# A change to a kernel

A Trainium2 kernel in raw Bass. Each change is traced through the code before it is run; then its result is given, and at the end why.

## The inputs

From the reference program:

~~~python
kernel_name = 'mk_macaron_d2_jaxref_r8_2ab22f'
~~~

The reference program's inputs, by name, type and shape:

~~~text
L0_attn_x: float32 [8, 512, 128]
L0_attn_norm_in_g: float32 [128]
L0_attn_norm_in_b: float32 [128]
L0_attn_Wqkv: float32 [6, 384, 128]
L0_attn_bqkv: float32 [6, 384]
L0_attn_Wo: float32 [6, 128, 128]
L0_attn_bo: float32 [6, 128]
L0_attn_ln1_g: float32 [6, 128]
L0_attn_ln1_b: float32 [6, 128]
L0_attn_ln2_g: float32 [6, 128]
L0_attn_ln2_b: float32 [6, 128]
L0_attn_W1: float32 [6, 512, 128]
L0_attn_b1: float32 [6, 512]
L0_attn_W2: float32 [6, 128, 512]
L0_attn_b2: float32 [6, 128]
L0_ffn_gate_w: float32 [128, 8]
L0_ffn_w1: float32 [8, 128, 512]
L0_ffn_b1: float32 [8, 512]
L0_ffn_w2: float32 [8, 512, 128]
L0_ffn_b2: float32 [8, 128]
L1_attn_Wq: float32 [128, 128]
L1_attn_Wk: float32 [128, 128]
L1_attn_Wv: float32 [128, 128]
L1_attn_Wf1: float32 [128, 8]
L1_attn_Wf2: float32 [8, 128]
L1_attn_Wg: float32 [128, 16]
L1_attn_Wo1: float32 [128, 8]
L1_attn_Wo2: float32 [8, 128]
L1_attn_ln_w: float32 [128]
L1_attn_Wout: float32 [128, 128]
L1_ffn_ln1_g: float32 [128]
L1_ffn_ln1_b: float32 [128]
L1_ffn_ln2_g: float32 [128]
L1_ffn_ln2_b: float32 [128]
L1_ffn_Wq: float32 [128, 128]
L1_ffn_bq: float32 [128]
L1_ffn_Wk: float32 [128, 128]
L1_ffn_bk: float32 [128]
L1_ffn_Wv: float32 [128, 128]
L1_ffn_bv: float32 [128]
L1_ffn_Wo: float32 [128, 128]
L1_ffn_bo: float32 [128]
L1_ffn_Wr: float32 [128, 8]
L1_ffn_br: float32 [8]
L1_ffn_e_w1: float32 [8, 128, 512]
L1_ffn_e_b1: float32 [8, 512]
L1_ffn_e_w2: float32 [8, 512, 128]
L1_ffn_e_b2: float32 [8, 128]
~~~

## The kernel

This version passes the check below. Parts that the changes do not touch are left out, as marked.

~~~python
from contextlib import ExitStack
import numpy as np
import concourse.bass as bass
from concourse import mybir
F32 = mybir.dt.float32
BF16 = mybir.dt.bfloat16
I32 = mybir.dt.int32
U32 = mybir.dt.uint32
ALU = mybir.AluOpType
ACT = mybir.ActivationFunctionType
AX_X = mybir.AxisListType.X
P = 128
BATCHES, TOKENS = 8, 512
TPB = TOKENS // P
TILES = BATCHES * TPB
# ... lines 16 to 19 left out
EXPERTS = 8
# ... lines 21 to 23 left out
NO_SCORE = 3e38
# ... lines 25 to 29 left out
START = 1
# ... lines 31 to 40 left out
        self.eng, self.sem = eng, sem
    def add(self, ins):
        ins.then_inc(self.sem, 1)
        self.n += 1
# ... lines 45 to 76 left out
class AttentionPhase:
    def __init__(self, sem, tag, src):
        self.src = src
        both = (0, 1)
        self.scored = [ScoreItem(i, vs, KPAD, P * (i + 1)) for i, vs in
                       ((3, (0,)), (3, (1,)), (2, (0,)), (2, (1,)), (1, both), (0, both))]
        self.turned = [TurnedItem(j, vs, P * j, TOKENS - P * j) for j, vs in
# ... lines 84 to 110 left out
class LayerPipeline:
    STAGES, UNITS, ITEMS, LEAD, LAG, SLOTS = LAYERS * BATCHES, 2 * LAYERS * BATCHES, TPB, 5, 2, 3
    D_BANKS, A_BANKS, SUMS = (0, 1, 2, 3), (4, 5, 7), 6
    def __init__(self, sem):
        both = (0, 1)
        self.scored = [ScoreItem(0, both, 0, KPAD + P, True)] + \
            [ScoreItem(i, both, KPAD + P * (i - 1), 2 * P) for i in range(1, TPB)]
        self.turned = [TurnedItem(j, both, P * j, min(2 * P, TOKENS - P * j)) for j in range(TPB)]
# ... lines 119 to 130 left out
        for use in self.first_projections():
# ... lines 132 to 161 left out
        at, uses = (r, i, half), []
# ... lines 163 to 186 left out
    def d_bank(self, *use):
        return self.D_BANKS[self.D[use] % len(self.D_BANKS)]
    def a_bank(self, *use):
        return self.A_BANKS[self.A[use] % len(self.A_BANKS)]
    def values_at(self, u, i):
# ... lines 192 to 198 stand in the diff
        self.T_ev = sem(tag + "T_ev")
        self.up_done = sem(tag + "up_done")
# ... lines 201 to 212 stand in the diff
class RoutedPhase:
    RING = 8
    GROUPS = SLOTS // TPB
    MOVES = GROUPS // 2
    CONSTANTS = 7
    def __init__(self, sem):
# ... lines 219 to 227 left out
        self.T_ev = sem("s_T_ev")
# ... lines 229 to 234 left out
    def tile(self, use, j):
        return SLOTS * use + j
    def group(self, use, g):
        return self.GROUPS * use + g
# ... lines 239 to 250 left out
class RecurrencePhase:
    GROUPS, CHUNK, BANKS, BY_ACT = BATCHES, P, (4, 6), ("rows", "small", "f", "gate")
    QUERIES = TOKENS - SEEN
    def __init__(self, sem):
# ... lines 255 to 268 left out
        self.step = sem("r_step")
# ... lines 270 to 280 left out
        self.y_done = sem("r_y_done")
        self.x_done = sem("r_x_done")
        self.z_ev = sem("r_z_ev")
        self.use, self.consumed, counts = {}, [], [0, 0]
        for g in range(self.GROUPS):
# ... lines 286 to 304 left out
def build(nc, d, out):
    ctx = ExitStack()
    with ctx:
        def sb(name, shape, dt=F32):
            return ctx.enter_context(nc.sbuf_tensor(name, shape, dt))
        def sem(name):
            return ctx.enter_context(nc.semaphore(name))
        ps = ctx.enter_context(nc.psum_tensor("ps", [P, 8, 512], F32))
        X = sb("X", [P, TILES, P])
# ... lines 314 to 333 left out
        ident = sb("ident", [P, P])
        mask_win = sb("mask_win", [P, 2 * P], BF16)
        mask_win0 = sb("mask_win0", [P, KPAD + P], BF16)
        mask_cau = sb("mask_cau", [P, TOKENS], BF16)
# ... lines 338 to 348 left out
        zero = sb("zero", [P, P])
        ones = sb("ones", [P, P])
        rt = [sb(f"rt{i}", [P, TILES, EXPERTS]) for i in range(4)]
        C = sb("C", [P, TILES, EXPERTS])
# ... lines 353 to 363 left out
        at = [0]
        def take(*shape):
            n = int(np.prod(shape))
            v = arena[:, at[0]:at[0] + n]
            at[0] += n
            assert at[0] <= 34048
            if len(shape) == 2:
                v = v.rearrange("p (a b) -> p a b", b=shape[1])
            if len(shape) == 3:
                v = v.rearrange("p (a b c) -> p a b c", b=shape[1], c=shape[2])
            return v
        A = take(TILES, P)
        H = take(TILES, P)
        Q = [[take(2, TOKENS) for _ in range(2)] for _ in range(2)]
        K = [[take(KPAD + TOKENS) for _ in range(2)] for _ in range(2)]
        Vx = [take(TPB, HEADS * 32) for _ in range(2)]
        PT = [take(4 * 512) for _ in range(2)]
        On, ODs = [None, None], [None, None]
        On[0], ODs[0] = take(TPB, P), take(TOKENS)
        spare = at[0]
        On[1], ODs[1] = take(TPB, P), take(TOKENS)
        at[0] += 16
        Nm = [take(TPB, P) for _ in range(2)]
# ... lines 387 to 391 left out
        zT = [take(TPB * P) for _ in range(2)]
        hid = [take(512) for _ in range(2)]
        rows_at = at[0]
        zs = [take(TPB, P) for _ in range(2)]
        Cs = [take(TPB, EXPERTS) for _ in range(2)]
        cT = [take(TPB * P) for _ in range(2)]
# ... lines 398 to 400 left out
        at[0] = TILES * P
        aws, arows, fw1s, fw2s, frows, wqks = ([aw[:], take(4, P)], [arow[:], take(4, P)], [fw1[:], take(HID)],
                                               [fw2[:], take(CHUNKS, P)], [frow[:], take(3, P)], [wqk, take(4, P)])
        hids = hid + [take(512) for _ in range(2)]
        assert at[0] <= 2 * TILES * P
        at[0] = rows_at
        PTs = PT + [take(4 * 512)]
        at[0] = spare
        junk0 = take(8, KPAD + P)
        nbos, nb2s = ([sb(f"{n}{q}", [P, 1]) for q in range(2)] for n in ("nbo", "nb2"))
        at[0] = 2 * TILES * P
# ... lines 412 to 415 left out
        assert at[0] <= 2 * TILES * P + 2 * 2 * 2 * TOKENS + 2 * 2 * (KPAD + TOKENS)
        Y = w1.rearrange("p e (t k) -> p (e t) k", k=P)
        slot_of = C[:, 0:TPB, :].rearrange("p a b -> p (a b)").bitcast(U32)
        at[0] = 2 * TILES * P
        before = take(P)
# ... lines 421 to 430 left out
        at[0] = 0
        HT = take(TILES * P)
        KW = [take(CH, 2, HD) for _ in range(2)]
        assert at[0] == 2 * TILES * P
        HR = [z.rearrange("p (i k) -> p i k", k=P) for z in zT]
        at[0] = 2 * TILES * P
        UA = [take(CH, 2, HD) for _ in range(2)][::-1]
        KD, FD, VD = (take(HD, CH) for _ in range(3))
        QD = {2: take(HD, 3 * CH - (TOKENS - SEEN)), 3: take(HD, CH)}
        KT = take(CH, HD)
        FT, VT = ([take(CH, HD) for _ in range(2)] for _ in range(2))
        stk, stv, stq, stf = (take(TOKENS) for _ in range(4))
# ... lines 443 to 448 left out
        OQ = take(STEP_RING, HD, HD)
        GATE = take(BATCHES, OUT)
        assert at[0] <= rows_at - 2 * TPB * P - 2 * 512
        at[0] = rows_at
        zR, small = take(TOKENS), take(TOKENS)
# ... lines 454 to 459 stand in the diff
        at[0] = 0
        OF = take(BATCHES, SEEN)
        at[0] = 2 * TILES * P + 2 * CH * HD
        EX = take(BATCHES, TOKENS)
        assert at[0] <= 2 * TILES * P + 4 * CH * HD + 3 * HD * CH
        chunks = TOKENS // CH
# ... lines 466 to 485 left out
        moe = ExpertPhase(sem, "m_")
# ... lines 487 to 494 left out
        yb_done = sem("yb_done")
        yb_ev = sem("yb_ev")
# ... lines 497 to 500 left out
        def gate(eng):
            eng.sem_inc(sink, 1)
# ... lines 503 to 525 left out
        def _(sp):
# ... lines 527 to 547 left out
            def load_first_biases(a):
                with nc.allow_non_contiguous_dma(reason="small bias columns"):
# ... lines 550 to 554 left out
            load(X[:], d["x"].rearrange("b (i p) f -> p (b i) f", p=P))
# ... lines 556 to 563 left out
            sp.dma_start(xs.rearrange("(j p) f -> p j f", p=P), zero[:].unsqueeze(1).broadcast_to([P, SLOTS, P]))\
# ... lines 565 to 570 left out
            def routed_experts(use):
# ... lines 572 to 581 left out
                def results(k):
                    sp.wait_ge(S1.y_ev, S1.group(use, 2 * k + 2))
# ... lines 584 to 651 left out
            for g in range(R.GROUPS):
# ... lines 653 to 660 left out
            for b in range(BATCHES):
                sp.wait_ge(moe.acc_done, moe.result(1, b, EXPERTS - 1) + 2 + START)
                sp.dma_start(out.rearrange("b (i p) f -> p b i f", p=P)[:, b], X[:, TPB * b:TPB * (b + 1), :])\
# ... lines 664 to 666 left out
        def _(pool):
# ... lines 668 to 687 left out
            pool.memset(ident[:], 0.0).then_inc(const_ready, 1)
# ... lines 689 to 691 left out
            pool.memset(zero[:], 0.0).then_inc(const_ready, 1)
# ... lines 693 to 854 left out
            for s in (cau.od_ev, cau.shared_ev):
                pool.sem_inc(s, START)
            pool.sem_inc(cau.max_done, MAX_START)
            pool.sem_inc(cau.exp_done, EXP_START)
            pool.sem_inc(cau.pv_done, PV_START)
            for s in (moe.T_done, moe.T_ev, moe.gelu_done, moe.acc_done):
                pool.sem_inc(s, START)
            pool.sem_inc(yb_ev, START)
# ... lines 863 to 873 left out
            def recurrent_experts():
# ... lines 875 to 881 left out
                for c in range(R.GROUPS // 2):
# ... lines 883 to 886 left out
                    pool.sem_inc(R.rn_ready, 1)
# ... lines 888 to 890 left out
                pool.wait_ge(R.kt_ready, R.GROUPS // 2)
                pool.wait_ge(R.step, R.CHUNK * (R.GROUPS // 2 - 1) + 1)
# ... lines 893 to 910 left out
        def _(pe):
# ... lines 912 to 915 left out
            def layers():
# ... lines 917 to 951 left out
                def project_values(n):
                    bank = ring_a("v", n)
                    for i in range(TPB):
                        m = pe.matmul(ps[:, bank, i * P:(i + 1) * P], zT[0][:, i * P:(i + 1) * P],
                                      aws[n // BATCHES % 2][:, 2, :], start=(i == 0), stop=(i == TPB - 1),
                                      skip_group_check=True)
# ... lines 958 to 1014 left out
                def turned_score(m, k):
# ... lines 1016 to 1021 left out
                    for h in range(2):
                        lo, hi = 64 * h, min(64 * h + 192, t.w)
                        m = pe.matmul(out[64 * h:64 * h + 64, :, lo:hi], K[p][r][rows, t.k0 + lo:t.k0 + lo + 64],
                                      Q[p][r][rows, 0:2, t.q0 + lo:t.q0 + hi], start=True, stop=True,
                                      skip_group_check=True)
# ... lines 1027 to 1116 left out
            def attention(S, u0, m0):
                def bank7(use):
                    pe.wait_ge(S.shared_ev, use + START)
# ... lines 1120 to 1135 left out
                def project_values(p, use):
                    bank7(use)
                    for i in range(TPB):
                        m = pe.matmul(ps[:, 7, i * P:(i + 1) * P], zT[p][:, i * P:(i + 1) * P],
                                      aw[:, 2, :], start=(i == 0), stop=(i == TPB - 1),
                                      skip_group_check=True)
# ... lines 1142 to 1148 left out
                def sums_turned(b, r, use):
                    bank7(use)
                    pe.wait_ge(S.od_ev, S.unit(u0, b, r) + 1 + START)
                    for i in range(TPB):
                        m = pe.transpose(ps[:, 7, i * P:(i + 1) * P], ODs[r][:, i * P:(i + 1) * P], ident[:])
# ... lines 1154 to 1157 left out
                def project_out(use):
                    bank7(use)
                    for i in range(TPB):
                        m = pe.matmul(ps[:, 7, i * P:(i + 1) * P], OT[:, i, :], aw[:, 3, :],
                                      start=(i == 0), stop=(i == TPB - 1), skip_group_check=True)
# ... lines 1163 to 1182 left out
                def score(b, p, r, i, g, v):
# ... lines 1184 to 1188 left out
                    m = pe.matmul(ps[:, g, s.at(v):s.at(v) + s.kw], Q[p][r][rows, v, s.tile * P:(s.tile + 1) * P],
                                  K[p][r][rows, s.k0:s.k0 + s.kw], start=True, stop=True, skip_group_check=True)
                    if v == s.vs[-1]:
                        m.then_inc(S.s_done, 1)
                def turned_score(b, p, r, i, k):
# ... lines 1194 to 1198 left out
                    pe.matmul(ps[:, 4 + k % 2, 0:w].rearrange("p (v q) -> p v q", q=t.w),
                              K[p][r][rows, t.k0:t.k0 + P],
                              Q[p][r][rows, t.vs[0]:t.vs[-1] + 1, t.q0:t.q0 + t.w],
                              start=True, stop=True, skip_group_check=True).then_inc(S.t_done, 1)
# ... lines 1203 to 1214 left out
                def values(b, p, r, i):
                    t = S.turned[i]
                    pe.wait_ge(S.mask_done, S.item(u0, b, r, i) + 1)
                    if i == 0:
                        pe.wait_ge(S.od_ev, S.unit(u0, b, r) + START)
                    nv = len(t.vs)
                    for j, v in enumerate(t.vs):
                        for k, g in enumerate(T_ORDER):
                            at = 32 * (8 * r + 2 * g + v) - SLOT * v
                            m = pe.matmul(ps[32 * g:32 * g + 32, 6, t.q0:t.q0 + t.w], Vx[p][:, t.block, at:at + 32],
                                          PT[i % 2][:, (nv * k + j) * t.w:(nv * k + j + 1) * t.w],
                                          start=(i == 0 and j == 0),
                                          stop=True, skip_group_check=True)
                    m.then_inc(S.pv_done, 1)
                def stage(b, p, first=False, last=False):
                    for ph in range(2):
# ... lines 1231 to 1240 left out
                        for i in range(S.items):
                            if i == 0:
                                if ahead:
                                    pe.wait_ge(S.shared_ev, keys + 1 + START)
                                pe.wait_ge(S.shared_ev, max0 + 1 + START)
                            if i == 1:
                                pe.wait_ge(S.shared_ev, max1 + 1 + START)
# ... lines 1248 to 1262 left out
                for r in range(2):
                    if r == 0:
                        pe.wait_ge(S.shared_ev, use("zT") + 1 + START)
# ... lines 1266 to 1280 left out
                pe.wait_ge(S.shared_ev, use("wo") + 1 + START)
            def expert_pre(v0):
# ... lines 1283 to 1286 left out
                def logits(b):
                    pe.wait_ge(pT_ev, v0 + b + 1)
                    for t in range(TPB * b, TPB * (b + 1)):
                        m = pe.matmul(ps[:, 6, t * EXPERTS:(t + 1) * EXPERTS],
                                      rows(b)[:, t % TPB * P:(t % TPB + 1) * P], gate_w[:],
                                      start=(t == 0), stop=(t == TILES - 1), skip_group_check=True)
# ... lines 1293 to 1309 left out
            def routed_experts(use):
                def turn(g):
                    n = S1.group(use, g)
                    pe.wait_ge(S1.x_in[g // 2], 16 * (use + 1))
                    if n >= 2:
                        pe.wait_ge(S1.T_ev, n - 1)
                    turn_rows(5 + g % 2, XS[:, TPB * g:TPB * (g + 1), :], S1.T_done)
                def up(j):
                    n, g = S1.tile(use, j), j // TPB
                    pe.wait_ge(S1.T_ev, S1.group(use, g) + 1)
# ... lines 1320 to 1322 left out
                    for c in range(CHUNKS):
                        m = pe.matmul(ps[:, n % 3, c * P:(c + 1) * P], w1[:, j % S1.RING, c * P:(c + 1) * P],
                                      zT[g % 2][:, j % TPB * P:(j % TPB + 1) * P], start=(c == 0),
                                      stop=(c == CHUNKS - 1), skip_group_check=True)
                    m.then_inc(S1.up_done, 1)
                def down(j):
                    n, g, i = S1.tile(use, j), j // TPB, j % TPB
                    if i == 0 and S1.group(use, g) >= 2:
                        pe.wait_ge(S1.y_ev, S1.group(use, g) - 1)
                    pe.wait_ge(S1.gelu_done, n + 1)
                    y = ps[:, 3 + g % 2, i * P:(i + 1) * P]
                    for c in range(CHUNKS):
                        pe.matmul(y, hid[n % 2][:, c * P:(c + 1) * P], w2[:, j % S1.RING, c, :],
                                  start=(i == 0 and c == 0), stop=False, skip_group_check=True)
                    pe.matmul(y, owner[0:EXPERTS, j:j + 1].broadcast_to([EXPERTS, P]), eb2[:], start=False,
                              stop=True, skip_group_check=True).then_inc(S1.down_done, 1)
# ... lines 1339 to 1341 left out
                for j in range(SLOTS):
# ... lines 1343 to 1345 left out
                    if j % TPB == TPB - 1 and j // TPB + 2 < S1.GROUPS:
# ... lines 1347 to 1353 left out
            layers()
            barrier(pe, PH_LAYERS)
            expert_pre(BATCHES)
            barrier(pe, PH_MOE2)
            routed_experts(1)
            def dense(use):
# ... lines 1360 to 1376 stand in the diff
                    return HT.rearrange("p (b j t) -> p j b t", j=TPB, t=P)[:, g // 2, TPB * (g % 2):TPB * (g % 2 + 1)]
                def up(g, e, c):
                    pe.wait_ge(S.gelu_done, S.result(use, g, e) * CHUNKS + c + START)
                    out = ps[:, c % 2, :]
                    pe.matmul(out if use else out.rearrange("p (i t) -> p i t", t=P), E1(e)[:, c * P:(c + 1) * P],
                              rows(g), start=True, stop=True).then_inc(S.up_done, 1)
                def down(g, e, c):
                    pe.wait_ge(S.gelu_done, S.result(use, g, e) * CHUNKS + c + 2 + START)
                    if c == 0:
                        pe.wait_ge(S.acc_done, S.result(use, g, e) + START)
                    for i in range(TPB):
                        m = pe.matmul(ps[:, 2 + e % 2, i * P:(i + 1) * P], hid[c % 2][:, i * P:(i + 1) * P],
                                      E2(e)[:, c, :], start=(c == 0 and i == 0), stop=(c == CHUNKS - 1),
                                      skip_group_check=True)
                    if c == CHUNKS - 1:
                        m.then_inc(S.y_done, 1)
# ... lines 1393 to 1400 left out
                def project(g):
                    turned = bank(g, "rows")
                    pe.wait_ge(R.h_ready, g + 1)
                    for i in range(TPB):
                        m = pe.transpose(turned[:, i * P:(i + 1) * P], HR[g % 2][:, i, :], ident[:])
                    m.then_inc(R.p_done, 1)
                    first, n, _ = R.gated(g)
                    out = bank(g, "small")
                    consumed(g, "rows")
                    pe.matmul(out[0:8, :], fw1[:, 0:8], zR, start=True, stop=True, skip_group_check=True)
                    pe.matmul(out[32:32 + HEADS, :], fw1[:, 16:32], zR, start=True, stop=True, skip_group_check=True)
                    pe.matmul(out[64:72, 0:TPB * n].rearrange("p (i t) -> p i t", t=n), fw1[:, 8:16],
                              zR.rearrange("p (i t) -> p i t", i=TPB)[:, :, first::3], start=True, stop=True,
                              skip_group_check=True).then_inc(R.p_done, 1)
# ... lines 1415 to 1424 left out
                for g in range(S.GROUPS):
                    beside = use == 0 and g % 2
                    for s, (e, c) in enumerate(order):
# ... lines 1428 to 1431 left out
                            biases(g)
                        if s == 20 and g + 1 < S.GROUPS:
                            turn(g + 1)
                        if s == 15 and beside:
                            project(g - 1)
                        if s:
# ... lines 1438 to 1445 stand in the diff
            attention(cau, 0, 0)
            expert_pre(2 * BATCHES)
            dense(0)
            pe.wait_ge(R.w_ready, 1)
            pe.matmul(ps[:, 0, 0:P], ones[:], pos[:, 3, :], start=True, stop=True).then_inc(R.c_done, 1)
            barrier(pe, PH_REC)
            def gated_rows(b):
                if b >= 4:
                    pe.wait_ge(R.rows_var, b - 3)
                for i in range(TPB):
                    m = pe.transpose(ps[:, b % 4, i * P:(i + 1) * P], EX[:, b, i * P:(i + 1) * P], ident[:])
                m.then_inc(R.t_done, 1)
            def gated_out(b):
# ... lines 1459 to 1462 left out
                for i in range(TPB):
                    m = pe.matmul(ps[:, 4 + b % 4, i * P:(i + 1) * P], EX[:, b, i * P:(i + 1) * P], pos[:, 3, :],
                                  start=(i == 0), stop=(i == TPB - 1), skip_group_check=True)
                m.then_inc(R.y_done, 1)
# ... lines 1467 to 1477 left out
        def _(act):
            chain = Chain(act, a_chain)
            copy, exp, gelu, sigmoid = ACT.Copy, ACT.Exp, ACT.Gelu, ACT.Sigmoid
            act.sem_inc(moe.gelu_done, 1)
            def layers():
# ... lines 1483 to 1485 left out
                def rows_turned(n):
# ... lines 1487 to 1489 left out
                    act.activation(zT[0], bank, ACT.Identity, bias=nbos[n // BATCHES % 2][:]).then_inc(L.a_ev, 1)
                def queries(n, r):
                    bank = written("q", n, r)
                    for v in range(2):
                        m = act.activation(Q[n % 2][r][:, v, :], bank, ACT.Identity,
                                           bias=qbs[n // BATCHES % 2][:, r, v:v + 1], scale=hmv[:, v:v + 1])
                    m.then_inc(L.a_ev, 1)
                def keys(n, r):
                    bank = written("k", n, r)
                    k, bias = K[n % 2][r], colks[n // BATCHES % 2][:, r:r + 1]
                    if n % BATCHES < 2:
                        act.activation(k[:, 0:KPAD], zero[:, 0:KPAD], ACT.Identity, bias=bias)
                    act.activation(k[:, KPAD:], bank, ACT.Identity, bias=bias).then_inc(L.a_ev, 1)
                def values(n):
                    bank = written("v", n)
                    act.activation(Vx[n % 2].rearrange("p i (h k) -> p i h k", k=32)[:, :, :, 0:HD],
                                   bank.rearrange("p (i h k) -> p i h k", h=HEADS, k=HD), copy).then_inc(L.a_ev, 1)
                def heads_turned(s):
                    bank = written("oT", s)
                    act.activation(OT.rearrange("p a b -> p (a b)"), bank, ACT.Identity,
                                   bias=bvcs[s // BATCHES % 2][:]).then_inc(L.a_ev, 1)
                def ff_rows_turned(s):
                    bank = written("zT2", s)
                    act.wait_ge(L.rows_ready, 2 * (s // BATCHES) + 1)
                    act.activation(zT[1], bank, ACT.Identity, bias=nb2s[s // BATCHES % 2][:]).then_inc(L.a_ev, 1)
                def hidden(s, c):
                    bank = written("up", s, c)
                    act.activation(hids[c], bank, gelu, bias=fcols[s // BATCHES % 2][:, c:c + 1]).then_inc(L.a_ev, 1)
                def probs(m, k):
# ... lines 1519 to 1522 left out
                    act.activation(PTs[m % L.SLOTS][:, k * w:(k + 1) * w], bank[:, 0:w], exp, scale=-1.0)\
                        .then_inc(L.a_ev, 1)
                def pad_probs(u):
                    act.wait_ge(L.pad_ready, u + 1)
                    act.activation(pad_e[:, u // 2 % 2, u % 2, 0, :], pad_d[:, u % 2, :], exp, scale=-1.0)
                def sums(u):
# ... lines 1529 to 1531 left out
                    act.activation(ODs[0], ps[:, L.SUMS, :], copy).then_inc(L.od_ev, 1)
                def apply(kind, s):
                    act.wait_ge(L.rstd_ready, L.norm[kind, s] + 1)
                    for i in range(TPB):
                        t = TPB * (s % BATCHES) + i
                        m = act.activation(A[:, t, :], A[:, t, :], ACT.Identity, bias=r1[:, t:t + 1],
                                           scale=rstd[:, t:t + 1])
# ... lines 1539 to 1581 left out
            def attention(S, u0, m0):
                def written(use):
                    act.wait_ge(S.shared_done, use + 1)
                def rows_turned(p, use):
                    written(use)
                    act.activation(zT[p], ps[:, 7, :], copy).then_inc(S.shared_ev, 1)
                def queries(p, r, use):
                    written(use)
                    for v in range(2):
                        m = act.activation(Q[p][r][:, v, :], ps[:, 7, :], ACT.Identity, bias=qb[:, r, v:v + 1],
                                           scale=hmv[:, v:v + 1])
                    m.then_inc(S.shared_ev, 1)
                def keys(p, r, use):
                    written(use)
                    act.activation(K[p][r][:, KPAD:], ps[:, 7, :], ACT.Identity, bias=colk[:, r:r + 1])\
                        .then_inc(S.shared_ev, 1)
                def values(p, use):
                    written(use)
                    act.activation(Vx[p].rearrange("p i (h k) -> p i h k", k=32)[:, :, :, 0:HD],
                                   ps[:, 7, :].rearrange("p (i h k) -> p i h k", h=HEADS, k=HD), copy)\
                        .then_inc(S.shared_ev, 1)
                def heads_turned(use):
                    written(use)
                    act.activation(OT.rearrange("p a b -> p (a b)"), ps[:, 7, :], copy).then_inc(S.shared_ev, 1)
# ... lines 1606 to 1616 left out
                def probs(b, r, i, k):
# ... lines 1618 to 1623 left out
                    act.activation(PT[i % 2][:, k * w:(k + 1) * w], ps[:, 4 + k % 2, 0:w], exp, scale=-1.0)\
                        .then_inc(S.exp_done, 1)
                def sums(b, r):
                    act.wait_ge(S.pv_done, S.item(u0, b, r, S.items) + PV_START)
                    act.activation(ODs[r], ps[:, 6, :], copy).then_inc(S.od_ev, 1)
# ... lines 1629 to 1642 left out
                act.wait_ge(S.shared_ev, m0 + 1 + START)
# ... lines 1644 to 1654 left out
            def expert_pre(v0):
                for b in range(BATCHES):
                    act.wait_ge(pT_done, v0 + b + 1)
                    to = zT[b % 2] if v0 < 2 * BATCHES else HT[:, TPB * P * b:TPB * P * (b + 1)]
                    act.activation(to, ps[:, 5 + 2 * (b % 2), :], copy).then_inc(pT_ev, 1)
                act.wait_ge(d_ready, v0 // BATCHES + 1)
                act.activation(rt[1][:], rt[0][:], exp).then_inc(e_ready, 1)
            def routed_experts(use):
                def turned(g):
                    n = S1.group(use, g)
# ... lines 1665 to 1667 left out
                    act.activation(zT[g % 2], ps[:, 5 + g % 2, :], copy).then_inc(S1.T_ev, 1)
                def hidden(j):
# ... lines 1670 to 1673 left out
                    for c in range(CHUNKS):
                        at = slice(c * P, (c + 1) * P)
                        m = act.activation(hid[n % 2][:, at], ps[:, n % 3, at], gelu, bias=b1s[:, j, c:c + 1])
# ... lines 1677 to 1679 left out
                for j in range(SLOTS):
                    hidden(j)
                    if j % TPB == TPB - 1 and j // TPB + 2 < S1.GROUPS:
# ... lines 1683 to 1691 left out
            expert_pre(BATCHES)
            barrier(act, PH_MOE2)
            act.wait_ge(S1.routed, 2)
            routed_experts(1)
            def dense(use):
# ... lines 1697 to 1703 stand in the diff
                        n = TPB * g + i
                        m = act.activation(HR[g % 2][:, i, :], X[:, moe.tile(0, g, i), :], ACT.Identity,
                                           bias=r1[:, n:n + 1], scale=rstd[:, n:n + 1])
                    m.then_inc(R.h_ready, 1)
                def written(g, name):
                    act.wait_ge(R.p_done, R.use[g, name] + 1)
                    return ps[:, R.bank(g, name), :]
                def projected(g):
                    act.activation(zR, written(g, "rows"), copy).then_inc(R.pa_ev, 1)
# ... lines 1713 to 1716 left out
                    act.activation(small[0:8, :], low[0:8, :], copy)
                    act.activation(small[64:72, 0:TPB * n], low[64:72, 0:TPB * n], copy)
# ... lines 1719 to 1727 left out
                def by_time(c):
                    act.wait_ge(R.k_in, 128 * (c + 1))
                    if c:
                        act.wait_ge(R.pre_done, c)
                    if c >= 2:
                        act.wait_ge(R.step, R.CHUNK * (c - 1) + 1)
                    for dst, src in ((KT, KD), (FT[c % 2], FD), (VT[c % 2], VD)):
                        m = act.activation(dst, src.rearrange("p k t -> p t k"), copy)
                    m.then_inc(R.kt_ready, 1)
                if use == 0:
                    act.wait_ge(loaded, LAST_LOADED)
                for g in range(S.GROUPS):
                    beside = use == 0 and g % 2
                    for e in range(EXPERTS):
                        for c in range(CHUNKS):
                            act.wait_ge(S.up_done, S.result(use, g, e) * CHUNKS + c + 1)
                            act.activation(hid[c % 2], ps[:, c % 2, :], gelu, bias=B1(e)[:, c:c + 1])\
                                .then_inc(S.gelu_done, 1)
                            if (e, c) == (1, 3) and g == 0:
                                turn(g)
                            if (e, c) == (5, 0) and g + 1 < S.GROUPS:
                                turn(g + 1)
                            if (e, c) == (2, 3) and beside:
# ... lines 1751 to 1760 stand in the diff
            act.wait_ge(R.c_done, 1)
            act.activation(shift, ps[:, 0, 0:P], copy, scale=float(P)).then_inc(R.c_ready, 1)
            barrier(act, PH_REC)
            act.wait_ge(R.rows_rstd, 2)
            for b in range(2, BATCHES):
                act.wait_ge(R.y_done, b + 1)
                for i in range(TPB):
                    t = TPB * b + i
                    m = act.activation(A[:, t, :], ps[:, 4 + b % 4, i * P:(i + 1) * P], ACT.Identity,
                                       bias=zero[:, 0:1], scale=rstd[:, t:t + 1])
# ... lines 1771 to 1775 left out
        def _(dve):
            chain = Chain(dve, v_chain)
            norms = Tally()
            dve.sem_inc(moe.acc_done, 1)
# ... lines 1780 to 1804 left out
            def layers():
# ... lines 1806 to 1827 left out
                def maxima(m, g):
# ... lines 1829 to 1832 left out
                    for v in s.vs:
# ... lines 1834 to 1836 left out
                        x = dve.tensor_tensor_reduce(out=seen, in0=bank[:, s.at(v):s.at(v) + s.kw], in1=mask,
                                                     scale=1.0, scalar=NO_SCORE, op0=ALU.add, op1=ALU.min,
# ... lines 1839 to 1877 left out
                def shared(u, i, half):
                    for _, name, n, *r in L.shared(u, i, half):
# ... lines 1880 to 1894 left out
                for u in range(L.UNITS + 5):
# ... lines 1896 to 1904 left out
                    if r:
                        for _, name, n, *c in L.feed_forward(s):
# ... lines 1907 to 1910 left out
            def attention(S, u0, m0):
# ... lines 1912 to 1925 left out
                def project_out(b, use):
# ... lines 1927 to 1930 left out
                    dve.wait_ge(S.shared_ev, use + 1 + START)
# ... lines 1932 to 1958 left out
                def post_share(b):
                    chain.link(dve.scalar_tensor_tensor(out=tiles(X, b), in0=tiles(A, b), scalar=0.5,
                                                        in1=tiles(X, b), op0=ALU.mult, op1=ALU.add))
# ... lines 1962 to 1975 left out
                def maxima(b, r, i, g):
# ... lines 1977 to 1980 left out
                    for v in s.vs:
                        at = SLOT * (2 * g + v) + HD
                        m = dve.tensor_tensor_reduce(out=junk[:, g, s.at(v):s.at(v) + s.kw],
                                                     in0=ps[:, g, s.at(v):s.at(v) + s.kw], in1=mask,
                                                     scale=1.0, scalar=NO_SCORE, op0=ALU.add, op1=ALU.min,
# ... lines 1986 to 2013 left out
                for step in posts.values():
                    step(b)
# ... lines 2016 to 2056 left out
            def routed_experts(use):
                for g in range(S1.GROUPS):
# ... lines 2059 to 2061 left out
            def entry_stats(b):
                norm_stats(lambda t: X[:, TPB * b + t, :], TPB, TPB * b, E.var_ready)
            def summed(use, b):
                dve.wait_ge(S1.g_in[b], 16 * TPB * (use + 1))
                for t in range(TPB * b, TPB * (b + 1)):
                    chain.add(dve.scalar_tensor_tensor(out=X[:, t, :], in0=Y[:, t, :], scalar=r1[:, t:t + 1],
                                                       in1=X[:, t, :], op0=ALU.mult, op1=ALU.add))
                chain.join()
                entry_stats(b)
            def centred(b):
                if b < 2:
                    dve.wait_ge(R.x_done, b + 1)
                else:
                    dve.wait_ge(R.z_ev, b - 1)
                    chain.link(dve.tensor_tensor(tiles(X, b), tiles(A, b), tiles(X, b), ALU.add))
                for t in range(TPB * b, TPB * (b + 1)):
                    chain.add(dve.scalar_tensor_tensor(out=X[:, t, :], in0=shift, scalar=r1[:, t:t + 1],
                                                       in1=X[:, t, :], op0=ALU.mult, op1=ALU.add))
                chain.join()
                entry_stats(b)
            def scaled(dst, b, by):
                for t in range(TPB * b, TPB * (b + 1)):
                    chain.add(dve.tensor_scalar(dst[:, t, :], X[:, t, :], mv[:, t, 0:1], by[:, t:t + 1],
                                                ALU.subtract, ALU.mult))
            def normed(use, b):
                dve.wait_ge(E.rstd_ready, E.roots(use, b))
                if use:
                    scaled(A, b, rstd)
                dst, g, shift = (H, arow[:, 2, :], row(arow[:, 3, :])) if use else (A, crow[:, 0, :], pos[:])
                scaled(dst, b, r2)
# ... lines 2092 to 2109 left out
            def expert_pre(v0, first):
                use = v0 // BATCHES
                top1 = use < 2
                if top1:
                    if not first:
                        chain.link(dve.tensor_tensor(X[:], X[:], A, ALU.add))
                    norm_stats(lambda t: X[:, t, :], TILES)
                    norm_wait()
                    for b in range(BATCHES):
                        t0 = TPB * b
                        norm_apply(lambda t: H[:, t0 + t, :], lambda t: X[:, t0 + t, :], TPB, t0)
# ... lines 2121 to 2156 left out
                dve.tensor_tensor(C[:], rt[3][:], wide(r1), ALU.mult).then_inc(moe.c_ready, 1)
# ... lines 2158 to 2176 left out
            def add(use, g, e):
                S, n = moe, moe.result(use, g, e)
                if (g, e) == (0, 0):
                    dve.wait_ge(S.c_ready, use + 1)
                dve.wait_ge(S.y_done, n + 1)
                dve.wait_ge(S.acc_done, n + 1 + START)
                for i in range(TPB):
                    t = S.tile(use, g, i)
                    m = dve.scalar_tensor_tensor(
                        out=X[:, t, :], in0=ps[:, 2 + e % 2, i * P:(i + 1) * P],
# ... lines 2187 to 2199 stand in the diff
                    dve.wait_ge(S.acc_done, (g + 1) * EXPERTS + 1 + START)
                    norm_stats(lambda i: X[:, moe.tile(0, g, i), :], TPB, TPB * g, R.var_ready)
                def silu(g):
                    n = R.stored(g) - len(R.names(g)) + len(R.BY_ACT)
                    for name, to in (("k", stk), ("v", stv), ("q", stq)):
                        if name in R.names(g):
# ... lines 2206 to 2226 left out
                    chain.link(dve.tensor_reduce(C1, KT, AX_X, ALU.add))
                    chain.link(dve.tensor_tensor(KT, av, wide(C1), ALU.mult))
                    chain.link(dve.tensor_tensor(ua, ua, KT, ALU.add))
                    dve.engine_nop().then_inc(R.pre_done, 1)
                def beside(c, at):
# ... lines 2232 to 2252 stand in the diff
                    return dve.tensor_tensor(KV[:, t % 2], VT[q][:, at].unsqueeze(2).broadcast_to([P, HD, HD]),
                                             KW[q][:, at, 0, :].unsqueeze(1).broadcast_to([P, HD, HD]), ALU.mult)
                for e in range(EXPERTS):
                    add(0, 0, e)
                stats_of(0)
                for e in range(EXPERTS):
# ... lines 2259 to 2264 left out
                dve.memset(SH[:, STEP_RING - 1], 0.0).then_inc(R.step, 1)
                for t in range(TOKENS):
# ... lines 2267 to 2273 left out
                    dve.wait_ge(R.step, t + 1)
# ... lines 2275 to 2294 left out
                    dve.tensor_reduce(new.rearrange("p v k -> p (v k)"), MJ, AX_X, ALU.add).then_inc(R.step, 1)
                    if t >= R.QUERIES and j == STEP_RING - 1:
# ... lines 2297 to 2301 left out
                        dve.wait_ge(R.step, t + 2)
# ... lines 2303 to 2306 left out
                    beside(c, at)
# ... lines 2308 to 2319 left out
            for b in range(2):
                dve.wait_ge(R.rows_rstd, 1)
                dve.wait_ge(R.y_done, b + 1)
                for i in range(TPB):
                    t = TPB * b + i
                    m = dve.scalar_tensor_tensor(out=X[:, t, :], in0=ps[:, 4 + b % 4, i * P:(i + 1) * P],
                                                 scalar=rstd[:, t:t + 1], in1=X[:, t, :], op0=ALU.mult, op1=ALU.add)
# ... lines 2327 to 2330 left out
            for g in range(moe.GROUPS):
                for e in range(EXPERTS):
                    add(1, g, e)
def newton(eng, chain, y, w, t):
    chain.link(eng.tensor_scalar(y.bitcast(I32), w.bitcast(I32), -0.5, MAGIC, ALU.mult, ALU.add))
    for _ in range(3):
# ... lines 2337 to 2340 left out
def _lay_out(x):
# ... lines 2342 to 2366 left out
    where = np.arange(TOKENS, dtype=np.float32)[:, None]
# ... lines 2368 to 2373 left out
def kernel(**inputs):
# ... lines 2375 to 2380 left out
    out = nc.dram_tensor("out_0_dram", (BATCHES, TOKENS, P), F32, kind="ExternalOutput").ap()
# ... lines 2382 to 2384 left out
~~~

## The check

Each version is built for the chip and then run in the instruction-level simulator with its race detector on. The run must end, and the outputs must be finite and agree with the reference within bounds. A version can fail by a data race, a semaphore race, a deadlock, NaN or inf, wrong values, a read of memory that it has not written, or a refusal by the build. The simulator fills memory that was never written with NaN and refuses most reads of bytes that still belong to an earlier tile.

## Change 1, to the kernel above

~~~diff
--- before.py
+++ after.py
@@ -192,7 +192,7 @@
         m = self.ITEMS * u + i - self.LAG
         return m if 0 <= m < self.ITEMS * self.UNITS else None
 class ExpertPhase:
-    GROUPS = BATCHES
+    GROUPS, FIRST_SCALED = BATCHES, 2
     def __init__(self, sem, tag):
         self.c_ready = sem(tag + "c_ready")
         self.T_done = sem(tag + "T_done")
@@ -201,12 +201,17 @@
         self.gelu_done = sem(tag + "gelu_done")
         self.y_done = sem(tag + "y_done")
         self.acc_done = sem(tag + "acc_done")
+        self.add_done = sem(tag + "add_done")
     def tile(self, use, g, i):
         return TPB * g + i if use else TPB * (TPB * (g % 2) + i) + g // 2
     def step(self, use):
         return 1 if use else TPB
     def group(self, use, g):
         return self.GROUPS * use + g
+    def scaled(self, use, g):
+        return use == 0 and g >= self.FIRST_SCALED
+    def addition(self, g, e):
+        return (g - self.FIRST_SCALED) * EXPERTS + e
     def result(self, use, g, e):
         return self.group(use, g) * EXPERTS + e
 SLOTS = TILES + EXPERTS
@@ -454,6 +459,7 @@
         shift = zR[:, 0:P]
         at[0] = junk_at
         OD = take(HD, SEEN)
+        scaled = [take(TOKENS) for _ in range(2)]
         N2, RN, T1 = (frow[:, k, :] for k in range(3))
         C1 = fw1[:, 32:32 + CH]
         G1 = [fw2[:, 2 + q, :] for q in range(2)]
@@ -1360,17 +1366,28 @@
                 S = moe
                 order = [(e, c) for e in range(EXPERTS) for c in range(CHUNKS)]
                 def turn(g):
-                    pe.wait_ge(yb_ev, S.group(use, g) + START)
+                    pe.wait_ge(S.T_ev, S.group(use, g) + START)
                     pe.wait_ge(S.c_ready, use + 1)
                     for i in range(TPB):
-                        m = pe.transpose(ps[0:EXPERTS, 7, i * P:(i + 1) * P], C[:, S.tile(use, g, i), :], ident[:])
+                        m = pe.transpose(ps[0:EXPERTS, 5, i * P:(i + 1) * P], C[:, S.tile(use, g, i), :], ident[:])
                     m.then_inc(S.T_done, 1)
                 def biases(g):
                     pe.wait_ge(S.T_ev, S.group(use, g) + 1 + START)
+                    pe.wait_ge(yb_ev, S.group(use, g) + START)
+                    alone = not S.scaled(use, g)
                     for i in range(TPB):
                         m = pe.matmul(ps[:, 7, i * P:(i + 1) * P], cT[g % 2][0:EXPERTS, i * P:(i + 1) * P], eb2[:],
-                                      start=(i == 0), stop=(i == TPB - 1), skip_group_check=True)
-                    m.then_inc(yb_done, 1)
+                                      start=(i == 0), stop=alone and i == TPB - 1, skip_group_check=True)
+                    if alone:
+                        m.then_inc(yb_done, 1)
+                def add(g, e):
+                    pe.wait_ge(S.acc_done, S.result(use, g, e) + 2 + START)
+                    m = pe.matmul(ps[:, 7, :], ident[:], scaled[e % 2], start=False, stop=e == EXPERTS - 1,
+                                  skip_group_check=True)
+                    m.then_inc(S.add_done, 1)
+                    if e == EXPERTS - 1:
+                        pe.wait_ge(S.add_done, S.addition(g, e) + 1)
+                        pe.sem_inc(yb_done, 1)
                 def rows(g):
                     if use:
                         return HT[:, TPB * P * g:TPB * P * (g + 1)]
@@ -1438,8 +1455,16 @@
                             down(g, *order[s - 1])
                         elif g and (use or beside):
                             down(g - 1, *order[-1])
+                        if c == 3 and e and s > 9 and S.scaled(use, g):
+                            if e == 2:
+                                add(g, 0)
+                            add(g, e - 1)
+                        if s == 5 and beside and S.scaled(use, g - 1):
+                            add(g - 1, EXPERTS - 1)
                     if beside:
                         down(g, *order[-1])
+                        if S.scaled(use, g):
+                            add(g, EXPERTS - 1)
                         project(g)
                 if use:
                     down(S.GROUPS - 1, *order[-1])
@@ -1697,7 +1722,17 @@
                 S = moe
                 def turn(g):
                     act.wait_ge(S.T_done, S.group(use, g) + 1 + START)
-                    act.activation(cT[g % 2][0:EXPERTS, :], ps[0:EXPERTS, 7, :], copy).then_inc(S.T_ev, 1)
+                    act.activation(cT[g % 2][0:EXPERTS, :], ps[0:EXPERTS, 5, :], copy).then_inc(S.T_ev, 1)
+                def scale(g, e):
+                    n = S.result(use, g, e)
+                    act.wait_ge(S.y_done, n + 1)
+                    if S.addition(g, e) >= 2:
+                        act.wait_ge(S.add_done, S.addition(g, e) - 1)
+                    for i in range(TPB):
+                        m = act.activation(scaled[e % 2][:, i * P:(i + 1) * P], ps[:, 2 + e % 2, i * P:(i + 1) * P],
+                                           ACT.Identity, bias=zero[:, 0:1],
+                                           scale=C[:, S.tile(use, g, i), e:e + 1])
+                    m.then_inc(S.acc_done, 1)
                 def normed(g):
                     act.wait_ge(R.rstd_ready, g + 1)
                     for i in range(TPB):
@@ -1751,10 +1786,19 @@
                                 normed(g - 1)
                             if (e, c) == (3, 3) and beside:
                                 projected(g - 1)
+                            if (e, c) == (1, 3) and use == 0 and g in (4, 6):
+                                by_time(g // 2 - 1)
+                            if c == 1 and e and S.scaled(use, g):
+                                scale(g, e - 1)
+                            if (e, c) == (0, 3) and beside and S.scaled(use, g - 1):
+                                scale(g - 1, EXPERTS - 1)
                     if beside:
+                        if S.scaled(use, g):
+                            scale(g, EXPERTS - 1)
                         normed(g)
                         projected(g)
-                        by_time(g // 2)
+                        if g in (1, S.GROUPS - 1):
+                            by_time(g // 2)
             attention(cau, 0, 0)
             expert_pre(2 * BATCHES)
             dense(0)
@@ -2187,13 +2231,15 @@
                         scalar=C[:, t, e:e + 1], in1=X[:, t, :], op0=ALU.mult, op1=ALU.add)
                 m.then_inc(S.acc_done, 1)
                 if e == 3:
-                    n = S.group(use, g)
-                    dve.wait_ge(yb_done, n + 1)
-                    dve.wait_ge(S.acc_done, n * EXPERTS + e + 2 + START)
-                    x = X[:, S.tile(use, g, 0):S.tile(use, g, TPB - 1) + 1:S.step(use), :]
-                    dve.tensor_tensor(x, ps[:, 7, :].rearrange("p (i k) -> p i k", k=P), x, ALU.add)\
-                        .then_inc(yb_ev, 1)
-                    dve.wait_ge(yb_ev, n + 1 + START)
+                    dve.wait_ge(S.acc_done, n + 2 + START)
+                    add_bank(use, g)
+            def add_bank(use, g):
+                S, n = moe, moe.group(use, g)
+                dve.wait_ge(yb_done, n + 1)
+                x = X[:, S.tile(use, g, 0):S.tile(use, g, TPB - 1) + 1:S.step(use), :]
+                dve.tensor_tensor(x, ps[:, 7, :].rearrange("p (i k) -> p i k", k=P), x, ALU.add)\
+                    .then_inc(yb_ev, 1)
+                dve.wait_ge(yb_ev, n + 1 + START)
             def recurrent_experts():
                 S, last = moe, R.CHUNK - 1
                 def stats_of(g):
@@ -2232,21 +2278,17 @@
                     g = 2 * c + 2
                     if g >= R.GROUPS:
                         return
-                    if at % 5 == 4 and at < 40:
-                        add(0, g, at // 5)
-                    if at == 40:
+                    if at == 36:
+                        add_bank(0, g)
                         stats_of(g)
-                    if at in (44, 49, 54):
-                        add(0, g + 1, (at - 44) // 5)
-                    if at == 58:
+                    if at == 60:
                         silu(g)
-                    if at in (61, 66, 71, 76, 81):
-                        add(0, g + 1, 3 + (at - 61) // 5)
-                    if at == 82:
+                    if at == 86:
+                        add_bank(0, g + 1)
                         stats_of(g + 1)
-                    if at == 102:
+                    if at == 106:
                         silu(g + 1)
-                    if at == 121:
+                    if at == 123:
                         lengths(c + 1)
                 def outer(t):
                     q, at = t // R.CHUNK % 2, t % R.CHUNK
~~~

### Trace

1. Hunks in order.
 - `ExpertPhase` gains `FIRST_SCALED = 2`, semaphore `add_done`, and helpers `scaled` and `addition`.
 - The arena gains `scaled`, two [P, 512] fp32 views after `OD` at `junk_at`.
 - PE: `turn` moves from bank 7 to bank 5 and waits `T_ev`. `biases` takes the `yb_ev` wait and leaves its group open for scaled groups. `add` accumulates ident × `scaled[e % 2]` into bank 7. Calls sit at c == 3, at s == 5 and at the end of odd groups.
 - ACT: `turn` reads bank 5. `scale` reads bank 2 + e%2, writes `scaled` and increments `acc_done`. `by_time` moves for chunks 1 and 2.
 - DVE: `add_bank` is split out of `add`, and `beside` drops its adds.

2. `acc_done` base. DVE adds 1 and pool adds START = 1, so it starts at 2. After result n it is n+3. `down` for n waits n+1, meaning result n-2 is drained. `add` waits n+2 on DVE and n+3 on PE (`result + 2 + START`). These agree.

3. `acc_done` now has two incrementing engines. Can ACT's increment for result 16 stand in for DVE's for 15? `scale(2, 0)` waits only `y_done` 17, and that implies only results up to 14. However, ACT ends g=1 with `normed(1)`, waiting `rstd_ready` 2. That follows `var_ready` from `stats_of(1)`, which waited `acc_done` 18, the value after result 15. PE's `project(1)` also waits `h_ready` 2. All DVE increments therefore precede ACT's. At the other end, DVE's result 64 waits 66, reached only after ACT's result 63. The handovers are ordered.

4. `scaled` slots. Addition k waits `add_done >= k-1`, so addition k-2 has completed. For g=2: `scale(2,0)` at s=5, `scale(2,1)` at s=9, and PE adds both at s=11. `scale(2,2)` at s=13 waits 1. Then (2,3) is written at s=17 and added at s=19; (2,6) is written at s=29 and added at s=31. (2,7) is written by ACT at g=3, s=3, and added by PE at g=3, s=5. `scale(3,0)` at s=5 is k=8 and waits 7, which is (2,6). `scale(3,1)` at s=9 waits 8, which is (2,7), already issued at s=5. Each buffer is written before its read and is released before rewriting.

5. Can PE and ACT block each other around these? `down(3,1,0)` at s=5 waits result (2,7), scaled at s=3, where `y_done` came from `down(2, last)` at s=0. In an even group, `down(4,1,0)` needs (3,7), finished at the end of g=3. At that end PE issues `down(3, last)`, then `add(3,7)`, then `project(3)`; ACT does `scale(3,7)`, then `normed(3)`. The sequences match.

6. Bank 7 accumulation. `biases` uses start at i=0 only. The Trainium skill's PSUM page says this clears the whole bank's written bits, and the later slices overwrite clear bits and set them. Each `add` with start=False then accumulates over all 512 columns. Its operands are fp32 SBUF and its output is one bank. The exact condition on the call of `biases(g)` is left out. For g=0 it needs ACT's `turn` at s=7, and `s > 9` holds the first addition to s=11; nothing printed places it later. Eight additions per group: 0 and 1 at e=2, 2 to 6 at e=3..7, then the seventh index separately. At e=7 PE waits `add_done` at `addition+1` before `sem_inc(yb_done)`, so this is not the sequencer-only signal made without a completion wait that the PSUM page warns of.

7. Bank 7 release. `yb_ev` starts at 1; `biases(g)` waits g+1, reached by `add_bank(g-1)`. Before g=3's `biases`, `add(2,7)` at s=5 has gone out. DVE serves `add_bank(0,2)` at step 36 without needing g=3. The use 1 value continues at 9.

8. Bank 5. Its earlier user is `expert_pre` (5 and 7). Logits waited `pT_ev` and C's `c_ready` follows them, and `turn` waits `c_ready`. Recurrence banks are (4, 6). The next PE transpose waits `T_ev` at `group + START`, so ACT's previous read is done. `cT[g % 2]`: ACT's `turn(g+1)` follows PE's transpose, issued after `biases(g-1)`. The TensorE page says matmuls complete in program order, so losing the `yb_ev` wait leaves no overwrite.

9. Recurrence cycle check. Chunk 0 does `add_bank(0,2)` at 36, `silu(2)` at 60, `add_bank(0,3)` at 86, `silu(3)` at 106, `lengths(1)` at 123. PE's `project(2)` at g=3, s=15 needs `normed(2)` at ACT s=11, which needs stats at step 36. `project(3)` needs stats at 86. `by_time(1)`, now at g=4, s=7, waits `k_in` 256, tied to stored groups 2 and 3, and `pre_done` 1; neither needs g=4. `lengths(1)` at 123 then finds it. `biases(4)` needs only step 86. Chunk 1: `add_bank(0,4)` needs g=5, s=5, past `by_time(1)`. `by_time(2)` at g=6, s=7 waits `step` 129, chunk 0's end, before overwriting `FT[0]`. `by_time(3)` ends g=7 with `step` 257. No cycle closes on the printed lines; the bodies of `lengths` and pool's loop are left out.

10. DVE. In `add`, n stays the result, so `n + 2 + START` equals the old expression. `add_bank` waits `yb_done`, writes X, and waits `yb_ev` before `stats_of` reads X. For g >= 2 nothing else adds to X, and each expert is counted once in bank 7.

11. Names and operands. DVE's local `def scaled(dst, b, by)` shadows the buffer only inside the DVE function, while ACT and PE use the list. `C[:, tile, e:e+1]` is a [P,1] scale on ACT, its writer ordered through `c_ready`, `T_done`. `zero[:, 0:1]` and `ident` are still used after this phase, so they are live. C's next writing comes past PH_REC.

12. Space. `scaled` needs 1024 floats after `OD`; `junk_at` and SEEN are left out, so the total cannot be formed. Attention's junk is dead by dense(0), DVE having left it before `c_ready`. `zR` and `small` start at `rows_at` instead.

13. Forecast. The riskiest access is ACT's increment of `acc_done` together with its reuse of the drained banks, closed by ACT's `rstd_ready` wait in `normed(1)`. Second is the rewriting of `scaled`, closed by the `add_done` wait. Remaining doubt lies in the unseen arena layout and pool waits. The version should pass.

Verdict before the run: it passes the check (chance of passing: 80 in 100).

### Result

The version passed the check. It also gave the right result on a Trainium2 chip.

## Why change 1 passed

A near version failed with a data race:

~~~text
PsumBankConflict: PSUM bank conflict (core 0): Activation READ(ps) and the earlier DVE READ(ps) both use PSUM bank 7, partitions 0-31, and nothing orders them: the earlier instruction is DVE instruction #9789 and engine Activation is only synchronized with DVE instructions through #9784.
Prior Instruction I-62063 : DVE TensorTensor wait:S[yb_done]>=1 out=[dt.float32@X_set:[[4096, 128], [512, 4], [1, 128]]] in=[dt.float32@ps_set+3584:[[4096, 128], [1, 512]], dt.float32@X_set:[[4096, 128], [512, 4], [1, 128]]] op=AluOpType.add  update:S[yb_ev]++1
[cut]
~~~

From that version to this one:

~~~diff
--- before.py
+++ after.py
@@ -1723,5 +1723,5 @@
                 def turn(g):
                     act.wait_ge(S.T_done, S.group(use, g) + 1 + START)
-                    act.activation(cT[g % 2][0:EXPERTS, :], ps[0:EXPERTS, 7, :], copy).then_inc(S.T_ev, 1)
+                    act.activation(cT[g % 2][0:EXPERTS, :], ps[0:EXPERTS, 5, :], copy).then_inc(S.T_ev, 1)
                 def scale(g, e):
                     n = S.result(use, g, e)
~~~

The weak spot is the gate transpose, which loses its order against DVE's use of bank 7. Before the change, PE's `turn` waited `yb_ev` before writing bank 7. ACT's read, waiting on `T_done`, therefore came after DVE's preceding bank-7 addition.

The change moves the `yb_ev` wait into `biases`, so `T_done` no longer carries that order. It stays correct because PE now transposes into bank 5 and ACT copies from the same place: `ps[0:EXPERTS, 5, :]`. Bank 7 is left to `biases`, PE's `add` and DVE's `add_bank`, with `yb_done` and `yb_ev` between them.

The near version differs only in ACT's source, bank 7. The message names a DVE read of bank 7 that waits `S[yb_done]>=1`, the first group's addition, and an ACT read ordered only through DVE #9784 against #9789. The ACT read is likely `turn(1)`: PE issues its transpose at s == 20, after `biases(0)`, with no wait for `add_bank(0, 0)`.

The deciding rule is in the Trainium skill's PSUM page and the message: two engines may not access one bank and quadrant at once, reads against reads included. ACT would also copy bank 7 while the transpose lies in bank 5; the resulting values were not run.

The trace in hindsight. The forecast was right. Step 8 decided it in part: it follows bank 5 through `c_ready` and `T_ev`. It asks only about overwriting, though, and never sets ACT's read against DVE's read of bank 7. Step 13 ranks other accesses as riskiest.

Step 7 is false in "without needing g=3": `add_bank(0, 2)` waits `yb_done` 3, which PE raises in `add(2, 7)`, issued in group 3 at s == 5. `biases(3)` in turn waits for `yb_ev` 4, which `add_bank(0, 2)` raises, so no cycle follows only if `biases(3)` is issued after `add(2, 7)`; the line that places it is left out, and the pass shows that the order held.

The place of `biases(g)`, the bodies of `lengths` and the pool loop, the arena total and C's next writing rested on left-out lines. The pass settles that these held in this build and run.

To carry over. When a PSUM tile moves to another bank and a wait moves with it, check that every engine's access names the new bank, and look for read-read pairs in the old bank that the moved wait used to order.
